# A change to a kernel

A Trainium2 kernel in raw Bass. Each change is traced through the code before it is run; then its result is given, and at the end why.

## The inputs

The reference program's inputs, by name, type and shape:

~~~text
x: float32 [64, 64, 1024]
cond_512: float32 [64, 128]
L0_cond_weights: float32 [4, 64, 64, 3]
L0_cond_biases: float32 [4, 64]
L0_cond_mod_w: float32 [4, 64, 128]
L0_cond_mod_b: float32 [4, 64]
L1_cond_weights: float32 [4, 64, 64, 3]
L1_cond_biases: float32 [4, 64]
L1_cond_mod_w: float32 [4, 64, 128]
L1_cond_mod_b: float32 [4, 64]
L2_cond_weights: float32 [4, 64, 64, 3]
L2_cond_biases: float32 [4, 64]
L2_cond_mod_w: float32 [4, 64, 128]
L2_cond_mod_b: float32 [4, 64]
L3_cond_weights: float32 [4, 64, 64, 3]
L3_cond_biases: float32 [4, 64]
L3_cond_mod_w: float32 [4, 64, 128]
L3_cond_mod_b: float32 [4, 64]
~~~

## The kernel

This version passes the check below. Parts that the changes do not touch are left out, as marked.

~~~python
from contextlib import ExitStack
import numpy as np
import concourse.bass as bass
from concourse import mybir
F32 = mybir.dt.float32
F32R = mybir.dt.float32r
ALU = mybir.AluOpType
ACT = mybir.ActivationFunctionType
IDENT = ACT.Identity
NB, C, L, SD = 64, 64, 1024, 128
NBLK, NLAY, K = 4, 4, 3
NL = NBLK * NLAY
SCALE = 1.0 / float(np.sqrt(C * K ** 2))
EPS = 1e-8
M = L // 2
# ... lines 16 to 20 left out
QS = 4
# ... lines 22 to 24 left out
NQ = NN // QS
V_LEAD, G_LEAD = 7, 4
V_LATE, G_LATE = {0: -3, 2: 1}, {1: 0}
NW = 2
# ... lines 29 to 31 left out
PARTS = (slice(2, 3), slice(0, 2), slice(3, 4))
NPART = len(PARTS)
BUILD = {36: 0, 40: 1}
BUILD_FIRST = {12: 0, 16: 1}
# ... lines 36 to 43 left out
WALL = OFF_W0 + 4 * C
NY, NO, NS_ = 8, 3, 8
YT, OT, ST = 0, NY * C, (NY + NO) * C
NSET = NS_ * C
HEAD = NB + 2 * NL + C
SMALL = HEAD + 7 * K + (8 + 3) * K
# ... lines 50 to 55 stand in the diff
Z_L, Z_R2, Z_R1 = 0, 1, 2
Y_IN, Y_R2, Y_R1, Y_OUT, Y_RX = 0, 1, 2, 3, 4
P_R2, P_R1, P_L, Q_R2, Q_R1, Q_L, B_L, B_R = range(8)
S_R2, S_R1, S_OUT, S_L, S_R = range(5)
ENDS = ((0, 1), (M - 2, M - 1), (M - 1, M))
def blur_table():
    t = np.zeros((2 * C, NJ * K), np.float32)
    for half in range(2):
        for j in range(NJ):
# ... lines 65 to 84 left out
def build(nc, x, ends, pack, taps, w3in, small, sets, out):
    ctx = ExitStack()
    with ctx:
        def sb(name, shape, dt=F32):
            return ctx.enter_context(nc.sbuf_tensor(name, shape, dt))
        def sem(name):
            return ctx.enter_context(nc.semaphore(name))
        ps = ctx.enter_context(nc.psum_tensor("ps", [128, 8, 512], F32))
        pk = sb("pk", [128, NBLK, WALL])
        w3f = sb("w3f", [128, NBLK, 2, C])
        misc = sb("misc", [128, SMALL])
        beta = sb("beta", [128, NB])[:, :]
        w0h = sb("w0h", [128, NW, 4, C], F32R)
        w0l = sb("w0l", [128, NW, 4, C], F32R)
# ... lines 99 to 106 stand in the diff
        names = ["S0", "T1", "bz", "bx", "E1", "E2", "D3", "ub", "sbb", "c3"]
        tab = {n: sb(f"t_{n}", [128, NBLK, NB]) for n in names}
        Bk = sb("Bk", [128, NBLK + 1, NB])
        X = sb("X", [128, NR * GS, XW])
        xh = [sb(f"xh{i}", [128, XW + 1], F32R) for i in range(3)]
        xl = [sb(f"xl{i}", [128, XW + 1], F32R) for i in range(3)]
        zh = [sb(f"zh{i}", [128, M + 4], F32R) for i in range(2)]
        zl = [sb(f"zl{i}", [128, M + 4], F32R) for i in range(2)]
        w3q = sb("w3q", [128, 2, QS, C])
# ... lines 116 to 123 stand in the diff
        xr = sb("xr", [128, 6, NB])
        xe = sb("xe", [128, 6, NB])
        ze = sb("ze", [128, 3, NB])
        yq = sb("yq", [128, 5, NB])
        ye = sb("ye", [128, 8, NB])
        se = sb("se", [128, 5, NB])
# ... lines 130 to 133 left out
        LC = NLAY * C
        scr = sb("scr", [128, LC * (K + 6) + 2 * NJ * C + 8 * C])
# ... lines 136 to 142 left out
        rf = [xcols(LC * (K + 6) + i * NJ * C, NJ * C).rearrange("p (j c) -> p j c", j=NJ) for i in range(2)]
        etmp = xcols(LC * (K + 6) + 2 * NJ * C, 8 * C).rearrange("p (j c) -> p j c", j=8)
# ... lines 145 to 159 left out
        s = {n: sem(f"s_{n}") for n in [
            "c_small", "w3in",
            "w2hi", "w0hi", "wl", "w2l", "w0l", "rp", "rf", "rhi", "rl", "rt", "rdd", "S0", "wsq", "w1t", "w2f", "wa2", "wa", "coef", "w0f", "wb", "w3rest",
            "ws", "wts", "Sp", "sq", "Dp", "var", "rcp", "var0", "sqrt", "e2", "warm",
            "Sp2", "sall", "wsq2", "sq2", "Dp2", "Dp01",
            "bv1", "bp1", "bv2", "bp2", "tabs",
# ... lines 166 to 172 stand in the diff
        s_pack = [sem(f"s_pack{k}") for k in range(NBLK)]
        s_taps = [sem(f"s_taps{k}") for k in range(NBLK)]
        s_sets = [sem(f"s_sets{k}") for k in range(NBLK)]
        NP = NR * GS // 2
        s_in = [sem(f"s_in{i}") for i in range(NP)]
        s_out = [sem(f"s_out{i}") for i in range(NP)]
# ... lines 179 to 186 left out
        def v_at(n):
            if n in V_LATE or n in V_LATE.values():
                return (V_LATE[n] + V_LEAD) // QS if n in V_LATE else None
            q, i = divmod(n + V_LEAD, QS)
            return q if i == 0 and 0 <= q < NQ else None
        def g_at(n):
            if n in G_LATE or n in G_LATE.values():
                return (G_LATE[n] + G_LEAD) // QS if n in G_LATE else None
            q, i = divmod(n + G_LEAD, QS)
# ... lines 196 to 207 left out
        def finished_at(n):
            first = (NBLK - 1) * NB
            start = first + EDGE_SLOT + EDGE_STEPS[-1] + 1
            done, at = [], first
            for i in range(start, n + 1):
                done = list(range(at, min(at + 4, i - 1, NN)))
                at += len(done)
# ... lines 215 to 230 left out
        def build_at(n):
            k, i = n // NB, n % NB
            at = [(0, BUILD_FIRST[n])] if n in BUILD_FIRST else []
            return at + ([(k + 1, BUILD[i])] if i in BUILD and k + 1 < NBLK else [])
# ... lines 235 to 241 left out
        def _(sp):
            def load(n):
                p, use = pair_of(n)
                st, k, b, sl = where(n)
                if use > 1:
                    sp.wait_ge(s_out[p], 32 * (use - 1))
                    if where(n - NR * GS)[1] < NBLK - 1:
                        sp.wait_ge(s["xr"], st - NR + 1)
                if k >= 1:
                    q, made = pair_of(n - NB)
                    sp.wait_ge(s_out[q], 32 * made)
                src = out if k else x
                sp.dma_start(X[:, sl:sl + 2, :], src[b:b + 2].rearrange("b p m -> p b m")).then_inc(s_in[p], 16)
            def store(n):
                p, use = pair_of(n)
                st, k, b, sl = where(n)
                if k < NBLK - 1:
                    sp.wait_ge(s["xnew"], n + 1)
                else:
                    sp.wait_ge(s["oed"], b + 1)
                if n == NN - 1:
                    sp.wait_ge(s["xlast"], 1)
                    sp.dma_start(out[b, :, 0:M // 2], X[:, sl, 0:M // 2]).then_inc(s["olast"], 16)
                    sp.wait_ge(s["xlast"], 2)
                    sp.dma_start(out[b, :, M // 2:XW], X[:, sl, M // 2:XW]).then_inc(s_out[p], 16)
                else:
                    sp.dma_start(out[b], X[:, sl, :]).then_inc(s_out[p], 16)
            sp.dma_start(misc[:, 0:HEAD], small[:, 0:HEAD]).then_inc(s["c_small"], 16)
            sp.dma_start(misc[:, HEAD:SMALL], small[:, HEAD:SMALL]).then_inc(s["coef"], 16)
            sp.dma_start(pk[:, 0, OFF_W2:OFF_WT], pack[0, :, OFF_W2:OFF_WT]).then_inc(s["w2f"], 16)
            sp.dma_start(pk[0:C, 0, OFF_WT + K * C:OFF_W1N], taps[0, 0:C, K * C:OFF_W1N - OFF_WT]).then_inc(s["wa"], 16)
            sp.dma_start(w3f[:, 0, :, :].rearrange("p j c -> p (j c)"), w3in[:, 0:2 * C]).then_inc(s["w3in"], 16)
            sp.dma_start(pk[:, 0, OFF_W0:WALL], taps[0, :, OFF_W0 - PACK:]).then_inc(s["w0f"], 16)
            load(0)
# ... lines 276 to 285 stand in the diff
            for n in range(6, 2 * GS, 2):
                load(n)
            sp.dma_start(w3f[:, 1:, :, :].rearrange("p k j c -> p (k j c)"), w3in[:, 2 * C:]).then_inc(s["w3rest"], 16)
            for n in range(2 * GS, NR * GS, 2):
                load(n)
            for k in range(1, NBLK):
                sp.dma_start(pk[:, k, 0:PACK], pack[k]).then_inc(s_pack[k], 16)
                sp.dma_start(pk[:, k, PACK:WALL], taps[k]).then_inc(s_taps[k], 16)
                if k == 1:
                    sp.dma_start(xe[:, :, :], ends).then_inc(s["xend"], 16)
            for n in range(NN + 4):
                if n < NN and sets_at(n) is not None:
                    k = sets_at(n)
                    sp.wait_ge(s["eto"], k + 1)
                    sp.dma_start(pk[:, k, ST:ST + NSET], sets[k]).then_inc(s_sets[k], 16)
# ... lines 301 to 306 left out
            for n in range(NN - NR * GS, NN, 2):
                p, use = pair_of(n)
                sp.wait_ge(s_out[p], 32 * use)
            sp.wait_ge(s["olast"], 16)
        @block.tensor
        def _(pe):
            fl = ps[:, EP:EP + 2, :].rearrange("p k n -> p (k n)")
            def twice(at, n, a, b, first=True, last=True):
                for h in range(2):
                    m = pe.matmul(fl[h * C:(h + 1) * C, at:at + n], a, b, start=first, stop=last, skip_group_check=True)
# ... lines 317 to 372 left out
            def add(out_ap, a, b, first=False, last=False):
                return pe.matmul(out_ap, a, b, start=first, stop=last, skip_group_check=True)
            def conv0(n):
                k, o = where(n)[1], ps[:, ZP + n % 2, :]
                ah, al, h, l = w0h[:, k % NW], w0l[:, k % NW], xh[n % 3], xl[n % 3]
# ... lines 378 to 380 left out
                for d in range(2):
                    add(o, ah[:, 2 * d:2 * d + 2, :], h[:, d:d + M], first=(d == 0))
# ... lines 383 to 390 left out
            def convg(n):
                q, i, b = n // QS, n % QS, n % 2
                o, h, l = ps[:, OP + b, :], gh[n // 2 % 3][:, b], gl[n // 2 % 3][:, b]
                taps_at = [(2 * j, slice(ZPAD + d, ZPAD + d + M)) for j, d in enumerate((1, 0, -1, -2))]
                if n == NN - 1:
                    pe.wait_ge(s["zlo"], n + 1)
                    pe.wait_ge(s["xnew"], n - 1)
                    for part, name in ((0, "cglast"), (M // 2, "convg")):
                        for j, d in enumerate((1, 0, -1, -2)):
                            c, to = slice(ZPAD + d + part, ZPAD + d + part + M // 2), ps[:, EP if part else OP + b, part:part + M // 2]
                            add(to, h[:, 2 * j:2 * j + 2, :], zh[b][:, c], first=(j == 0))
# ... lines 402 to 406 left out
                if n == 0:
                    pe.wait_ge(s["ghs0"], 2)
                elif i % 2 == 0 or n == 1:
                    pe.wait_ge(s["ghs"], 2 * q + 1 + i // 2)
                if n >= 2:
                    pe.wait_ge(s["xnew"], n - 1)
                for j, c in taps_at:
                    add(o, h[:, j:j + 2, :], zh[b][:, c], first=(j == 0))
                    add(o, h[:, j:j + 2, :], zl[b][:, c])
                if n == 0:
                    pe.wait_ge(s["gl0"], 1)
                elif i % 2 == 0 or n == 1:
                    pe.wait_ge(s["gl"], 2 * q + 1 + i // 2)
# ... lines 420 to 422 left out
            def v_products(q):
                k = STEPS[q * QS // GS][1]
                wh, wl, wd, wdl = w2h[:, k % NW], w2l[:, k % NW], w2d[:, k % NW], w2dl[:, k % NW]
                a = ps[:, VG, :].rearrange("p (o s c) -> p o s c", o=2, s=QS)
                b = ps[:, VG + 1, 0:QS * C].rearrange("p (s c) -> p s c", s=QS)
                left, right = slice(0, 2), slice(2, 4)
                pe.wait_ge(s["w2l"], k + 1)
                if q >= 1:
                    pe.wait_ge(s["gp"], q)
                pe.wait_ge(s["w3h"], q + 1)
                add(a[:, 0], wh[:, left, :], w3h[:, 0], first=True)
                add(a[:, 0], wl[:, left, :], w3h[:, 0])
                add(a[:, 1], wh[:, right, :], w3h[:, 0])
                add(a[:, 1], wl[:, right, :], w3h[:, 0])
                pe.wait_ge(s["w3l"], q + 1)
                add(a[:, 0], wh[:, left, :], w3l[:, :, :])
                add(a[:, 1], wh[:, right, :], w3l[:, :, :])
                pe.wait_ge(s["wl"], k + 1)
                add(a[:, 1], wd[:, left, :], w3h[:, 1])
# ... lines 442 to 480 stand in the diff
                def at(bank, slot, n=1, rows=slice(0, 128)):
                    return ps[rows, bank, slot * NB:(slot + n) * NB]
                top, low = slice(0, C), slice(C, 128)
                if stage == 0:
                    pe.wait_ge(s["xg"], k + 1)
                    pe.wait_ge(s["bv2"], k + 1)
                    for d in range(2):
                        m = mm(at(EP, 0, 3), w0f[:, k, 2 * d:2 * d + 2, :], xe[:, 3 * d:3 * d + 3, :], d == 0, d == 1)
                    m.then_inc(s["zE"], 1)
                elif stage == 1:
# ... lines 491 to 494 left out
                    for to, slot, of, first, last in ((Y_R2, 2, Z_R1, True, False), (Y_R2, 6, Z_R2, False, True),
                                                      (Y_R1, 4, Z_R1, True, True), (Y_OUT, 0, Z_L, True, True)):
                        mm(at(EP + 1, to, 1, top), yt[:, k, slot, :], ze[:, of, :], first, last)
                        mm(at(EP + 1, to, 1, low), yt[:, k, slot + 1, :], ze[:, of, :], first, last)
                    mm(at(EP + 1, Y_RX, 1, top), yt[:, k, 6, :], ze[:, Z_R1, :], True, True)
                    mm(at(EP + 1, Y_RX, 1, low), yt[:, k, 1, :], ze[:, Z_R1, :], True, False)
                    mm(at(EP + 1, Y_IN, 1, top), yt[:, k, 2, :], ze[:, Z_L, :], True, True)
                    mm(at(EP + 1, Y_RX, 1, low), yt[:, k, 5, :], ze[:, Z_R2, :], False, True).then_inc(s["yE"], 1)
                elif stage == 2:
# ... lines 504 to 508 left out
                    mm(at(EP, S_R2, 3), st_[:, k, 0:2, :], ye[:, P_R2:P_L + 1, :], True, False)
                    mm(at(EP, S_R2, 3), st_[:, k, 2:4, :], ye[:, Q_R2:Q_L + 1, :], False, True)
                    mm(at(EP, S_L), st_[:, k, 4:6, :], ye[:, B_L, :], True, True)
                    mm(at(EP, S_R), st_[:, k, 6:8, :], ye[:, B_R, :], True, True).then_inc(s["sE"], 1)
                else:
                    pe.wait_ge(s["se"], k + 1)
                    pe.wait_ge(s["eto"], k + 1)
                    mm(at(EP + 1, LEFT, 1, top), ot[:, k, 0, :], se[:, S_L, :], True, True)
                    mm(at(EP + 1, LEFT, 1, low), ot[:, k, 0, :], se[:, S_OUT, :], True, False)
                    mm(at(EP + 1, RIGHT, 1, top), ot[:, k, 0, :], se[:, S_R2, :], True, False)
                    mm(at(EP + 1, LEFT, 1, low), ot[:, k, 1, :], se[:, S_L, :], False, True)
                    mm(at(EP + 1, RIGHT, 1, top), ot[:, k, 1, :], se[:, S_R1, :], False, True)
                    mm(at(EP + 1, RIGHT, 1, low), ot[:, k, 2, :], se[:, S_R, :], True, True).then_inc(s["oE"], 1)
# ... lines 522 to 525 left out
            pe.wait_ge(s["z0"], 1)
            for n in range(NN):
# ... lines 528 to 536 left out
                if g_at(n) is not None and n not in G_LATE:
                    g_products(g_at(n))
                k, stage = edge_at(n)
                if k is not None and stage < 3:
# ... lines 541 to 545 left out
                if k is not None and stage == 3:
# ... lines 547 to 551 left out
                if v_at(n) is not None:
                    v_products(v_at(n))
        @block.scalar
        def _(act):
# ... lines 556 to 561 left out
            def w2hi(k):
                if k >= NW:
                    act.wait_ge(s["V"], (k - NW + 1) * NB // QS)
                act.activation(w2h[:, k % NW], w2f[:, k], ACT.Copy)
                for h in range(2):
                    ins = act.activation(w2d[h * C:(h + 1) * C, k % NW], w2f[0:C, k], ACT.Copy)
                ins.then_inc(s["w2hi"], 1)
            def w0hi(k):
                if k >= NW:
                    act.wait_ge(s["conv0"], (k - NW + 1) * NB)
                act.activation(w0h[:, k % NW], w0f[:, k], ACT.Copy).then_inc(s["w0hi"], 1)
            def rhi(k):
# ... lines 574 to 581 stand in the diff
            def w2lows():
                act.wait_ge(s["w2l"], 1)
                for h in range(2):
                    ins = act.activation(w2dl[h * C:(h + 1) * C, 0], w2l[0:C, 0].bitcast(F32), ACT.Copy)
                ins.then_inc(s["wl"], 1)
            def root(l, count):
                act.wait_ge(s["rcp"], count)
                act.activation(dall[:, l, :], tmp[:, l, :], ACT.Sqrt).then_inc(s["sqrt"], 1)
            def setup(k, stage):
# ... lines 591 to 597 left out
                elif stage == RECIP:
                    root(slice(0, NLAY), k + NPART)
# ... lines 600 to 602 left out
            def xhi(n):
# ... lines 604 to 612 left out
                act.activation(xh[n % 3][:, 0:XW], X[:, sl, :], ACT.Copy, scale=tab["S0"][:, k, b:b + 1]) \
                    .then_inc(s["xhi"], 1)
            def zhi(n):
# ... lines 616 to 623 left out
                act.activation(zh[n % 2][:, ZPAD:ZPAD + M], ps[:, ZP + n % 2, :], IDENT,
                               bias=tab["bx"][:, k, b:b + 1]).then_inc(s["zhi"], 1)
# ... lines 626 to 630 left out
            def w3hi(q):
                act.wait_ge(s["w3q"], q + 1)
                if q >= 1:
                    act.wait_ge(s["V"], q)
                act.activation(w3h[:, :, :, :], w3q[:, :, :, :], ACT.Copy).then_inc(s["w3h"], 1)
            def vhi(q):
                act.wait_ge(s["vf"], q + 1)
# ... lines 638 to 644 stand in the diff
                    act.wait_ge(s["convg"], 2 * (h - 2))
                src, dst = gp[:, 2 * (h % 2):2 * (h % 2) + 2, :, :], gh[h % 3]
                act.activation(dst[:, :, 0:8:2, :], src, ACT.Copy).then_inc(s["gh"], 1)
                act.activation(dst[C:128, :, 1:8:2, :], src[0:C], ACT.Copy)
                act.activation(dst[0:C, :, 1:6:2, :], src[C:128, :, 1:4, :], ACT.Copy).then_inc(s["ghs"], 1)
            def ghi_first(i):
                act.wait_ge(s["gp0"], i + 1)
                src, dst, of = gp[:, i], gh[0][:, i], "" if i else "0"
                act.activation(dst[:, 0:8:2, :], src, ACT.Copy).then_inc(s["gh" + of], 1)
                odd = act.activation(dst[C:128, 1:8:2, :], src[0:C], ACT.Copy)
                if i:
                    odd = act.activation(dst[0:C, 1:6:2, :], src[C:128, 1:4, :], ACT.Copy)
                odd.then_inc(s["ghs" + of], 1)
# ... lines 658 to 663 left out
            act.activation(ssq[:, 2, :], ps[0:C, EP, 2 * NB:3 * NB], ACT.Square, bias=vec[0:C, 2:3]).then_inc(s["sq2"], 1)
# ... lines 665 to 669 left out
            act.activation(w2h[:, 0], w2f[:, 0], ACT.Copy).then_inc(s["w2hi"], 1)
# ... lines 671 to 674 left out
            act.activation(tab["S0"][:, 0, :], sall[:, 0, :], ACT.Copy).then_inc(s["S0"], 1)
            for h in range(2):
                act.activation(w2d[h * C:(h + 1) * C, 0], w2f[0:C, 0], ACT.Copy)
# ... lines 678 to 681 left out
            for layers in (PARTS[1], PARTS[2]):
                act.activation(var[:, layers, :], ps[:, EP + 1, layers.start * NB:layers.stop * NB]
                               .rearrange("p (l b) -> p l b", b=NB), IDENT, bias=eps[:, 0:1], scale=SCALE * SCALE) \
                    .then_inc(s["var0"], 1)
            act.wait_ge(s["w0f"], 16)
            w0hi(0)
            rhi(0).then_inc(s["rhi"], 1)
            xhi(0)
# ... lines 690 to 696 stand in the diff
            zhi(1)
            ghi_first(1)
            ghi(1)
# ... lines 700 to 709 stand in the diff
                    zhi(n + 1)
                for half in range(2):
                    if n - 1 - half >= 0 and g_at(n - 1 - half) is not None:
                        ghi(2 * g_at(n - 1 - half) + half)
                if v_at(n - 1) is not None:
                    vhi(v_at(n - 1))
                k, stages = setup_at(n)
                for stage in stages:
                    setup(k, stage)
                if v_at(n + 1) is not None:
                    w3hi(v_at(n + 1))
                if where(n)[1] == NBLK - 1:
# ... lines 722 to 728 stand in the diff
                dve.wait_ge(s["dve_set"], chain[0])
            def bc(a, n):
                return a.unsqueeze(2).broadcast_to([a.shape[0], a.shape[1], n])
            fl = ps[:, EP:EP + 2, :].rearrange("p k n -> p (k n)")
            def recip(l, count):
                if count > NPART:
                    dve.wait_ge(s["var"], count - NPART)
                dve.reciprocal(tmp[:, l, :], var[:, l, :]).then_inc(s["rcp"], 1)
            def styles(k):
                dve.tensor_copy(tab["S0"][:, k, :], sall[:, 0, :]).then_inc(s["S0"], 1)
            def newton(l, count):
                dve.wait_ge(s["sqrt"], count)
                a, b, c = tmp[:, l, :], dall[:, l, :], var[:, l, :]
                link(dve.scalar_tensor_tensor(a, b, -0.5 * SCALE, b, ALU.mult, ALU.mult))
                link(dve.tensor_tensor(a, a, c, ALU.mult))
                link(dve.scalar_tensor_tensor(b, a, 1.5 * SCALE, b, ALU.add, ALU.mult))
            def setup(k, stage):
                T = {n: t[:, k, :] for n, t in tab.items()}
                mb, bi = vec[:, 4 * k:4 * k + 4], [vec[:, NL + 4 * k + l:NL + 4 * k + l + 1] for l in range(NLAY)]
                def ch(a):
                    return a.broadcast_to([128, NB])
                if stage == SQUARES:
                    dve.wait_ge(s["wsq"], k + 1)
                    link(dve.tensor_tensor(wsum, wsq[:, :, 0, :], wsq[:, :, 1, :], ALU.add))
                    dve.tensor_tensor(wsum, wsum, wsq[:, :, 2, :], ALU.add).then_inc(s["ws"], 1)
                elif stage == STYLE:
                    dve.wait_ge(s["Sp"], k + 1)
                    link(dve.tensor_tensor(sall, fl[:, 0:4 * NB].rearrange("p (l b) -> p l b", l=NLAY), bc(mb, NB), ALU.add))
# ... lines 757 to 762 left out
                elif stage == RECIP:
                    recip(slice(0, NLAY), k + NPART)
                elif stage == NEWTON:
                    newton(slice(0, NLAY), k + NPART)
                    dve.tensor_tensor(T["E2"], sall[:, 3, :], dall[:, 2, :], ALU.mult).then_inc(s["e2"], 1)
                elif stage == TABLES:
                    link(dve.scalar_tensor_tensor(tmp[:, 0, :], var[:, 0, :], 1.0 / (SCALE * SCALE), dall[:, 0, :],
                                                  ALU.mult, ALU.mult))
                    dve.tensor_tensor(T["T1"], dall[:, 0, :], dall[:, 1, :], ALU.mult)
                    dve.tensor_tensor(T["E1"], sall[:, 2, :], sall[:, 1, :], ALU.mult)
                    link(dve.tensor_tensor(T["bz"], tmp[:, 0, :], ch(bi[0]), ALU.mult))
                    dve.tensor_copy(T["D3"], dall[:, 3, :])
                    link(dve.scalar_tensor_tensor(T["ub"], sall[:, 2, :], 2.0, ch(bi[1]), ALU.mult, ALU.mult))
# ... lines 776 to 778 left out
                elif stage in (R_TAP0, R_TAP1, R_TAP2):
                    t = stage - R_TAP0
                    w = w1T[:, k, t, :].unsqueeze(1).broadcast_to([128, 5, C])
                    link(dve.tensor_tensor(rf[min(t, 1)][:, RJ], w, bc(coef.rearrange("p (j t) -> p j t", t=K)[:, RJ, t], C),
                                           ALU.mult))
                    if t == 1:
                        link(dve.tensor_tensor(rf[0][:, RJ], rf[0][:, RJ], rf[1][:, RJ], ALU.add))
                    elif t == 2:
                        dve.tensor_tensor(rf[0][:, RJ], rf[0][:, RJ], rf[1][:, RJ], ALU.add).then_inc(s["rf"], 1)
                elif stage == SPLIT_W:
                    dve.wait_ge(s["w2hi"], k + 1)
                    dve.wait_ge(s["w0hi"], k + 1)
                    dve.tensor_tensor(w0l[:, k % NW], w0f[:, k], w0h[:, k % NW].bitcast(F32), ALU.subtract).then_inc(s["w0l"], 1)
                    dve.tensor_tensor(w2l[:, k % NW], w2f[:, k], w2h[:, k % NW].bitcast(F32), ALU.subtract).then_inc(s["w2l"], 1)
                    for h in range(2):
                        ins = dve.tensor_tensor(w2dl[h * C:(h + 1) * C, k % NW], w2f[0:C, k], w2h[0:C, k % NW].bitcast(F32), ALU.subtract)
# ... lines 795 to 804 stand in the diff
                    if k >= 1:
                        dve.tensor_tensor(T["bx"], fl[:, NB:2 * NB], T["bz"], ALU.add)
                    link(dve.tensor_tensor(bv[:, 1, :], fl[0:C, 0:NB], T["E2"][0:C], ALU.mult))
                    dve.tensor_tensor(bv[:, 1, :], bv[:, 1, :], T["sbb"][0:C], ALU.add).then_inc(s["bv2"], 1)
                elif stage == BIAS_S:
                    dve.wait_ge(s["bp2"], k + 1)
                    if k < NBLK - 1:
                        dve.wait_ge(s["Sp"], k + 2)
                    link(dve.tensor_tensor(T["c3"], fl[:, 4 * NB:5 * NB], T["D3"], ALU.mult))
                    link(dve.tensor_tensor(beta, T["c3"], ch(bi[3]), ALU.add))
                    link(dve.tensor_scalar(T["c3"], T["c3"], -1.0, None, ALU.mult))
# ... lines 816 to 818 left out
            link(dve.memset(eps[:, :], EPS))
            def xlo(n):
                st, k, b, sl = where(n)
                dve.wait_ge(s["xhi"], n + 1)
                dve.scalar_tensor_tensor(xl[n % 3][:, 0:XW], X[:, sl, :], tab["S0"][:, k, b:b + 1],
                                         xh[n % 3][:, 0:XW].bitcast(F32), ALU.mult, ALU.subtract).then_inc(s["xlo"], 1)
            def zlo(n):
                st, k, b, sl = where(n)
                dve.wait_ge(s["zhi"], n + 1)
                dve.scalar_tensor_tensor(zl[n % 2][:, ZPAD:ZPAD + M], ps[:, ZP + n % 2, :], tab["bx"][:, k, b:b + 1],
                                         zh[n % 2][:, ZPAD:ZPAD + M].bitcast(F32), ALU.add, ALU.subtract) \
                    .then_inc(s["zlo"], 1)
            def xnew(n):
# ... lines 832 to 835 left out
                dve.scalar_tensor_tensor(X[:, sl, 0:M], ps[:, OP + n % 2, :], tab["D3"][:, k, b:b + 1], X[:, sl, 0:M],
                                         ALU.mult, ALU.add).then_inc(s["xnew"], 1)
            def xlast():
# ... lines 839 to 841 left out
                for part, name in ((0, "cglast"), (1, "convg")):
                    dve.wait_ge(s[name], 1 if part == 0 else n + 1)
                    c = slice(M // 2, M) if part else slice(0, M // 2)
                    dve.scalar_tensor_tensor(X[:, sl, c], ps[:, EP if part else OP + n % 2, c], tab["D3"][:, k, b:b + 1], X[:, sl, c],
                                             ALU.mult, ALU.add).then_inc(s["xlast"], 1)
            def vfull(q):
                st, k, b, sl = where(q * QS)
                dve.wait_ge(s["V"], q + 1)
                if q >= 1:
                    dve.wait_ge(s["vl"], q)
                e = tab["E1"][:, k, b:b + QS].unsqueeze(1).unsqueeze(3).broadcast_to([128, 3, QS, C])
                pv = ps[:, VG:VG + 2, :].rearrange("p k (o s c) -> p (k o) s c", s=QS, c=C)[:, 0:3]
                dve.tensor_tensor(vf[:, :, :, :], pv, e, ALU.mult).then_inc(s["vf"], 1)
# ... lines 855 to 872 stand in the diff
                dve.tensor_tensor(dst[:, :, 0:8:2, :], gp[:, 2 * (h % 2):2 * (h % 2) + 2, :, :],
                                  gh[h % 3][:, :, 0:8:2, :].bitcast(F32), ALU.subtract).then_inc(s["glr"], 1)
                dve.wait_ge(s["glr"], h + 1)
                dve.tensor_copy(dst[C:128, :, 1:8:2, :], dst[0:C, :, 0:8:2, :].bitcast(F32))
                dve.tensor_copy(dst[0:C, :, 1:6:2, :], dst[C:128, :, 2:8:2, :].bitcast(F32)).then_inc(s["gl"], 1)
            def edge(k, stage):
                def t(name, n):
                    return tab[name][:, k, :].unsqueeze(1).broadcast_to([128, n, NB])
                def got(bank, n):
                    return ps[:, bank, 0:n * NB].rearrange("p (e s) -> p e s", s=NB)
# ... lines 883 to 901 left out
            def w3first():
                dve.wait_ge(s["w3in"], 16)
                e = tab["E2"][:, 0, 0:QS].unsqueeze(1).unsqueeze(3).broadcast_to([128, 2, QS, C])
                w = w3f[:, 0, :, :].unsqueeze(2).broadcast_to([128, 2, QS, C])
                dve.tensor_tensor(w3q[:, :, :, :], w, e, ALU.mult).then_inc(s["w3q"], 1)
            def w3first_low():
                dve.wait_ge(s["w3h"], 1)
                hi = w3h[:, :, :, :].bitcast(F32)
                dve.tensor_tensor(w3l[:, :, :], w3q[:, 0], hi[:, 0], ALU.subtract)
                dve.tensor_tensor(w3h[C:128, 1], w3q[C:128, 1], hi[C:128, 1], ALU.subtract).then_inc(s["w3l"], 1)
            def glo_first(i):
                of = "" if i else "0"
                dve.wait_ge(s["gh" + of], 1)
                src, hi, dst = gp[:, i], gh[0][:, i], gl[0][:, i]
                dve.tensor_tensor(dst[:, 0:8:2, :], src, hi[:, 0:8:2, :].bitcast(F32), ALU.subtract).then_inc(s["glr" + of], 1)
                dve.wait_ge(s["glr" + of], 1)
                dve.tensor_copy(dst[C:128, 1:8:2, :], dst[0:C, 0:8:2, :].bitcast(F32))
                dve.tensor_copy(dst[0:C, 1:6:2, :], dst[C:128, 2:8:2, :].bitcast(F32)).then_inc(s["gl" + of], 1)
            def first_var(layers):
                lo, hi = 512 + layers.start * NB, 512 + layers.stop * NB
                link(dve.tensor_scalar(var[:, layers, :], fl[:, lo:hi].rearrange("p (l b) -> p l b", b=NB),
                                       SCALE * SCALE, EPS, ALU.mult, ALU.add))
            def first_tables():
                link(dve.scalar_tensor_tensor(T0["ub"], sall[:, 2, :], 2.0, bias0[1], ALU.mult, ALU.mult))
# ... lines 926 to 928 left out
            T0 = {n: t[:, 0, :] for n, t in tab.items()}
            bias0 = [vec[:, NL + l:NL + l + 1].broadcast_to([128, NB]) for l in range(NLAY)]
# ... lines 931 to 933 left out
            for t in range(2):
                w = w1T[:, 0, t, :].unsqueeze(1).broadcast_to([128, 5, C])
                dve.tensor_tensor(rf[t][:, RJ], w, bc(coef.rearrange("p (j t) -> p j t", t=K)[:, RJ, t], C), ALU.mult) \
# ... lines 937 to 948 left out
            dve.tensor_tensor(w2l[:, 0], w2f[:, 0], w2h[:, 0].bitcast(F32), ALU.subtract).then_inc(s["w2l"], 1)
# ... lines 950 to 952 left out
            dve.tensor_tensor(rf[0][:, RJ], rf[0][:, RJ], rf[1][:, RJ], ALU.add).then_inc(s["rf"], 1)
# ... lines 954 to 959 left out
            dve.tensor_tensor(T0["T1"], dall[:, 0, :], dall[:, 1, :], ALU.mult)
            link(dve.scalar_tensor_tensor(tmp[:, 0, :], var[:, 0, :], 1.0 / (SCALE * SCALE), dall[:, 0, :], ALU.mult, ALU.mult))
# ... lines 962 to 964 left out
            gscale(0, slice(0, 1)).then_inc(s["gp0"], 1)
            zlo(0)
            dve.wait_ge(s["gh0"], 1)
            dve.tensor_copy(gh[0][0:C, 0, 1:6:2, :], gh[0][C:128, 0, 2:8:2, :].bitcast(F32)).then_inc(s["ghs0"], 1)
            gscale(0, slice(1, 2)).then_inc(s["gp0"], 1)
            glo_first(0)
            gscale(0, slice(2, 4)).then_inc(s["gp"], 1)
# ... lines 972 to 979 left out
            link(dve.tensor_copy(T0["D3"], dall[:, 3, :]))
# ... lines 981 to 984 left out
            gscale(1).then_inc(s["gp"], 1)
            xlo(4)
            for n in range(2, NN):
# ... lines 988 to 992 left out
                if v_at(n - 1) is not None:
                    vlo(v_at(n - 1))
                if edge_at(n)[0] is not None:
# ... lines 996 to 1005 left out
                for half in range(2):
                    if n - 1 - half >= 0 and g_at(n - 1 - half) is not None:
                        glo(2 * g_at(n - 1 - half) + half)
                if v_at(n) is not None:
                    vfull(v_at(n))
                if g_at(n) is not None:
                    gscale(g_at(n)).then_inc(s["gp"], 1)
            xlast()
        @block.gpsimd
        def _(pool):
            counts, open_ = {"w3q": 1, "w3l": 1, "rp": 2}, {}
            def sig(ins, name="chp", by=1):
                ins.then_inc(s[name], by)
                counts[name] = open_[name] = counts.get(name, 0) + by
# ... lines 1020 to 1023 left out
            def link(ins):
                sig(ins)
                fence()
            def pads(a, cols):
                link(pool.memset(a[:, cols].bitcast(F32), 0.0))
            sig(pool.memset(warm[:, :], 0.0), "warm")
            for a in (zh[0], zh[1], zl[0], zl[1]):
                for cols in (slice(0, ZPAD), slice(ZPAD + M, ZPAD + M + 2)):
# ... lines 1032 to 1040 stand in the diff
            w = w1T[:, 0, 2, :].unsqueeze(1).broadcast_to([128, 5, C])
            c = coef.rearrange("p (j t) -> p j t", t=K)[:, RJ, 2].unsqueeze(2).broadcast_to([128, 5, C])
            link(pool.tensor_tensor(etmp[:, RJ], w, c, ALU.mult))
            sig(pool.tensor_tensor(rf[1][:, RJ], rf[1][:, RJ], etmp[:, RJ], ALU.add), "rp")
            pool.wait_ge(s["rf"], 1)
# ... lines 1046 to 1052 stand in the diff
                    pool.wait_ge(s["e2"], k)
                    pool.wait_ge(s["w3rest"], 16)
                pool.wait_ge(s["w3l"], q)
                e = tab["E2"][:, k, b:b + QS].unsqueeze(1).unsqueeze(3).broadcast_to([128, 2, QS, C])
                w = w3f[:, k, :, :].unsqueeze(2).broadcast_to([128, 2, QS, C])
                sig(pool.tensor_tensor(w3q[:, :, :, :], w, e, ALU.mult), "w3q")
            def w3lo(q):
                pool.wait_ge(s["w3h"], q + 1)
                fence()
                hi = w3h[:, :, :, :].bitcast(F32)
                link(pool.tensor_tensor(w3h[C:128, 1], w3q[C:128, 1], hi[C:128, 1], ALU.subtract))
                sig(pool.tensor_tensor(w3l[:, :, :], w3q[:, 0], hi[:, 0], ALU.subtract), "w3l")
            def build(k, i):
                if i == 0:
# ... lines 1067 to 1071 left out
                    pool.wait_ge(s["rl"], k + 1)
# ... lines 1073 to 1075 left out
                of = (slice(0, NY), slice(NY, NY + NO))[i]
                n = of.stop - of.start
                for t in range(K):
                    w = src[:, t, :].unsqueeze(1).broadcast_to([128, n, C])
                    c = ecoef[:, of, t].unsqueeze(2).broadcast_to([128, n, C])
                    link(pool.tensor_tensor(etmp[:, 0:n] if t else dst, w, c, ALU.mult))
                    if t:
                        sig(pool.tensor_tensor(dst, dst, etmp[:, 0:n], ALU.add), ("ety", "eto")[i] if t == K - 1 else "chp")
                        fence()
            def tap_sums(k):
# ... lines 1086 to 1091 left out
                link(pool.tensor_tensor(wts[:, :, :], wT[:, k, :, 0, :], wT[:, k, :, 1, :], ALU.add))
                sig(pool.tensor_tensor(wts[:, :, :], wts[:, :, :], wT[:, k, :, 2, :], ALU.add), "wts")
            def per_sample(name, k, cols):
                return tab[name][:, k, :].unsqueeze(1).broadcast_to([128, cols, NB])
            def gather(st):
# ... lines 1097 to 1099 left out
                for i, (a, b) in enumerate(ENDS):
                    sig(pool.tensor_copy(xr[:, i:6:3, g * GS:(g + 1) * GS], xv[:, :, a:b + 1].rearrange("p s c -> p c s")),
                        "xr" if i == 2 else "chp")
                fence()
            def ends_ready(k):
# ... lines 1105 to 1107 left out
                else:
# ... lines 1109 to 1112 left out
                    sig(pool.tensor_tensor(xr[C:128, 0:3:2], xr[C:128, 0:3:2], e[C:128], ALU.add))
                    sig(pool.tensor_tensor(xr[C:128, 4], xr[C:128, 4], e[C:128, RIGHT], ALU.add))
                    sig(pool.tensor_tensor(xr[0:C, 3:6:2], xr[0:C, 3:6:2], e[0:C], ALU.add))
                fence()
                ub = tab["ub"][:, k, :]
                sig(pool.tensor_copy(ye[C:128, Q_L], ub[C:128]))
                sig(pool.tensor_scalar(ye[0:C, B_L], ub[0:C], 0.125, None, ALU.mult))
                sig(pool.tensor_scalar(ye[C:128, B_R], ub[C:128], 0.125, None, ALU.mult))
# ... lines 1121 to 1129 left out
                sig(pool.tensor_tensor(ze[:, :, :], ze[:, :, :], per_sample("T1", k, 3), ALU.mult), "ze")
# ... lines 1131 to 1153 left out
            def edge_apply(st):
# ... lines 1155 to 1162 left out
                at, to = xv[C:128, :, 0:M:M - 1], xv[0:C, :, 1:M + 1:M - 1]
# ... lines 1164 to 1168 left out
            def finish(n):
# ... lines 1170 to 1176 left out
                at, to = X[C:128, sl, 0:M:M - 1], X[0:C, sl, 1:M + 1:M - 1]
# ... lines 1178 to 1182 left out
            pool.wait_ge(s["gl0"], 1)
# ... lines 1184 to 1274 left out
~~~

## The check

Each version is built for the chip and then run in the instruction-level simulator with its race detector on. The run must end, and the outputs must be finite and agree with the reference within bounds. A version can fail by a data race, a semaphore race, a deadlock, NaN or inf, wrong values, a read of memory that it has not written, or a refusal by the build. The simulator fills memory that was never written with NaN and refuses most reads of bytes that still belong to an earlier tile.

## Change 1, to the kernel above

~~~diff
--- before.py
+++ after.py
@@ -50,6 +50,7 @@
 LT = {2: 0, 0: 1, 3: 2}
 NJ = 7
 RJ = slice(1, 6)
+HJ, H_LAST, H_EXTRA = slice(2, 7), 1, slice(0, 8, 7)
 ALLBLUR = [1, 6, 15, 20, 15, 6, 1]
 ZP, OP, VG, EP = 0, 2, 4, 6
 LEFT, RIGHT = 0, 1
@@ -99,8 +100,8 @@
         w2h = sb("w2h", [128, NW, 4, C], F32R)
         w2l = sb("w2l", [128, NW, 4, C], F32R)
         w2d = sb("w2d", [128, NW, 4, C], F32R)
-        rh = sb("rh", [128, NW, NJ, C], F32R)
-        rl = sb("rl", [128, NW, NJ, C], F32R)
+        rh = sb("rh", [128, NW, NJ + 1, C], F32R)
+        rl = sb("rl", [128, NW, NJ + 1, C], F32R)
         w2dl = sb("w2dl", [128, NW, 4, C], F32R)
         rd = sb("rd", [128, NW, NJ, C], F32R)
         rdl = sb("rdl", [128, NW, NJ, C], F32R)
@@ -116,8 +117,8 @@
         w3h = sb("w3h", [128, 2, QS, C], F32R)
         w3l = sb("w3l", [128, QS, C], F32R)
         vf = sb("vf", [128, 3, QS, C])
-        vh = sb("vh", [128, 4, QS, C], F32R)
-        vl = sb("vl", [128, 2, QS, C], F32R)
+        vh = sb("vh", [128, 5, QS, C], F32R)
+        vl = sb("vl", [128, 3, QS, C], F32R)
         gp = sb("gp", [128, QS, 4, C])
         gh = [sb(f"gh{i}", [128, QS // 2, 8, C], F32R) for i in range(3)]
         gl = [sb(f"gl{i}", [128, QS // 2, 8, C], F32R) for i in range(3)]
@@ -166,7 +167,7 @@
             "z0", "bx0", "idle",
             "xhi", "xlo", "conv0", "zhi", "zlo", "convg", "cglast", "xnew", "xlast", "olast",
             "xb", "oed", "ety", "eto",
-            "w3q", "w3h", "w3l", "V", "vf", "vh", "vh2", "vl", "G", "gp0", "gp", "gh0", "ghs0", "glr0", "gl0", "gh", "ghs", "glr", "gl",
+            "w3q", "w3h", "w3l", "V", "vf", "vh", "vh2", "vl", "vends", "G", "gx", "gp0", "gp", "gh0", "ghs0", "glr0", "gl0", "gh", "ghs", "glr", "gl",
             "xend", "xr", "xg", "zE", "zv", "ze", "yE", "yv", "ye", "sE", "sv", "se", "oE", "ov", "en",
             "eap",
             "dve_set", "chp"]}
@@ -276,10 +277,13 @@
             load(2)
             sp.wait_ge(s["rhi"], 1)
             for h in range(2):
-                sp.dma_start(rd[h * C:(h + 1) * C, 0, RJ].bitcast(F32), rh[0:C, 0, RJ].bitcast(F32)).then_inc(s["rdd"], 16)
+                sp.dma_start(rd[h * C:(h + 1) * C, 0, RJ].bitcast(F32), rh[0:C, 0, HJ].bitcast(F32)).then_inc(s["rdd"], 16)
             sp.wait_ge(s["rl"], 1)
             for h in range(2):
-                sp.dma_start(rdl[h * C:(h + 1) * C, 0, RJ].bitcast(F32), rl[0:C, 0, RJ].bitcast(F32)).then_inc(s["rdd"], 16)
+                sp.dma_start(rdl[h * C:(h + 1) * C, 0, RJ].bitcast(F32), rl[0:C, 0, HJ].bitcast(F32)).then_inc(s["rdd"], 16)
+            for a in (rh, rl):
+                sp.dma_start(a[:, 0, H_EXTRA].bitcast(F32), a[:, 0, 2:4].bitcast(F32)).then_inc(s["rdd"], 16)
+                sp.dma_start(a[C:128, 0, H_LAST].bitcast(F32), a[0:C, 0, NJ - 1].bitcast(F32)).then_inc(s["rdd"], 16)
             load(4)
             sp.dma_start(pk[C:128, 0, OFF_WT:OFF_W1N], taps[0, C:128, 0:OFF_W1N - OFF_WT]).then_inc(s["wb"], 16)
             sp.dma_start(pk[:, 0, OFF_W1N:OFF_W0], taps[0, :, OFF_W1N - PACK:OFF_W0 - PACK]).then_inc(s["wb"], 16)
@@ -442,39 +446,35 @@
                 add(a[:, 1], wdl[:, left, :], w3h[:, 1], last=True)
                 add(b, wd[:, right, :], w3h[:, 1], first=True)
                 add(b, wdl[:, right, :], w3h[:, 1], last=True).then_inc(s["V"], 1)
-            def g_pairs():
-                for jw in range(NJ - 1):
-                    for sg in range(4):
-                        for o in range(3):
-                            if 4 * sg - 2 * o - 6 == 2 * jw - 8:
-                                sr = 3 - sg
-                                yield jw, o, ps[:, VG + sr // 2, sr % 2 * QS * C:(sr % 2 + 1) * QS * C], sr // 2, o < 2 and (jw, sg) != (0, 0)
             def g_products(q):
                 k = STEPS[q * QS // GS][1]
                 h, l, d, dl = rh[:, k % NW], rl[:, k % NW], rd[:, k % NW], rdl[:, k % NW]
+                outer, fifth, inner, split = (ps[:, VG + i // 2, i % 2 * QS * C:(i % 2 + 1) * QS * C] for i in range(4))
+                pairs = ((inner, 4, 0), (inner, 3, 1), (fifth, 5, 1))
+                alone = ((inner, 1, 4), (fifth, 3, 4), (split, 0, 3))
                 pe.wait_ge(s["rl"], k + 1)
                 pe.wait_ge(s["vh"], q + 1)
-                seen = set()
-                for jw, o, at, bank, both in g_pairs():
-                    if both:
-                        add(at, h[:, jw:jw + 2, :], vh[:, o, :, :], first=bank not in seen)
-                        add(at, l[:, jw:jw + 2, :], vh[:, o, :, :])
-                        seen.add(bank)
+                for i, (at, j, o) in enumerate(pairs):
+                    add(at, h[:, j:j + 2, :], vh[:, o, :, :], first=i in (0, 2))
+                    add(at, l[:, j:j + 2, :], vh[:, o, :, :])
                 pe.wait_ge(s["vl"], q + 1)
-                for jw, o, at, bank, both in g_pairs():
-                    if both:
-                        add(at, h[:, jw:jw + 2, :], vl[:, o, :, :])
+                for at, j, o in pairs:
+                    add(at, h[:, j:j + 2, :], vl[:, o, :, :])
                 if k == 0:
                     if q == 0:
-                        pe.wait_ge(s["rdd"], 64)
+                        pe.wait_ge(s["rdd"], 128)
                 else:
                     pe.wait_ge(s["rt"], k)
-                for jw, o, at, bank, both in g_pairs():
-                    if not both:
-                        add(at, d[:, jw:jw + 2, :], vh[:, o + 1, :, :], first=bank not in seen)
-                        m = add(at, dl[:, jw:jw + 2, :], vh[:, o + 1, :, :])
-                        seen.add(bank)
-                m.then_inc(s["G"], 1)
+                for at, j, o in alone:
+                    add(at, d[:, j:j + 2, :], vh[:, o, :, :])
+                    add(at, dl[:, j:j + 2, :], vh[:, o, :, :])
+                add(split, h[:, 6:8, :], vh[:, 0, :, :])
+                add(split, l[:, 6:8, :], vh[:, 0, :, :])
+                add(split, h[:, 6:8, :], vl[:, 0, :, :])
+                add(outer, h[:, 0:2, :], vh[:, 2, :, :])
+                add(outer, l[:, 0:2, :], vh[:, 2, :, :])
+                pe.wait_ge(s["vends"], q + 1)
+                add(outer, h[:, 0:2, :], vl[:, 2, :, :]).then_inc(s["G"], 1)
             def edge(k, stage):
                 def mm(out_ap, w, a, first, last):
                     return pe.matmul(out_ap, w, a, start=first, stop=last, skip_group_check=True)
@@ -574,8 +574,10 @@
                 act.wait_ge(s["rf"], k + 1)
                 if k >= NW:
                     act.wait_ge(s["G"], (k - NW + 1) * NB // QS)
-                return act.activation(rh[:, k % NW, RJ], rf[0][:, RJ], ACT.Copy)
+                return act.activation(rh[:, k % NW, HJ], rf[0][:, RJ], ACT.Copy)
             def rdouble(k):
+                act.activation(rh[:, k % NW, H_EXTRA], rf[0][:, 1:3], ACT.Copy)
+                act.activation(rh[C:128, k % NW, H_LAST], rf[0][0:C, NJ - 2], ACT.Copy)
                 for h in range(2):
                     ins = act.activation(rd[h * C:(h + 1) * C, k % NW, RJ], rf[0][0:C, RJ], ACT.Copy)
                 ins.then_inc(s["rhi"], 1)
@@ -638,7 +640,12 @@
                 if q >= 1:
                     act.wait_ge(s["G"], q)
                 act.activation(vh[:, 0:2, :, :], vf[:, 0:2, :, :], ACT.Copy).then_inc(s["vh"], 1)
-                act.activation(vh[0:C, 2:4, :, :], vf[0:C, 1:3, :, :], ACT.Copy).then_inc(s["vh2"], 1)
+                act.activation(vh[C:128, 2, :, :], vf[0:C, 2, :, :], ACT.Copy)
+                act.activation(vh[0:C, 2:5, :, :], vf[0:C, 0:3, :, :], ACT.Copy).then_inc(s["vh2"], 1)
+            def vends(q):
+                act.wait_ge(s["vl"], q + 1)
+                act.activation(vl[0:C, 2, :, :], vl[0:C, 0, :, :].bitcast(F32), ACT.Copy)
+                act.activation(vl[C:128, 2, :, :], vh[C:128, 4, :, :].bitcast(F32), ACT.Copy).then_inc(s["vends"], 1)
             def ghi(h):
                 act.wait_ge(s["gp"], h // 2 + 1)
                 if h >= 3:
@@ -690,7 +697,9 @@
             root(PARTS[1], 2)
             vhi(0)
             xhi(1)
+            vends(0)
             zhi(0)
+            act.wait_ge(s["z0"], 1)
             ghi_first(0)
             w3hi(1)
             xhi(2)
@@ -700,10 +709,13 @@
             vhi(1)
             root(PARTS[2], 3)
             zhi(2)
+            vends(1)
             xhi(3)
             xhi(4)
             w3hi(2)
             for n in range(2, NN):
+                if n > 2 and v_at(n - 2) is not None:
+                    vends(v_at(n - 2))
                 if n + 3 < NN:
                     xhi(n + 3)
                 if n + 1 < NN:
@@ -722,7 +734,7 @@
                     xb(n)
         @block.vector
         def _(dve):
-            chain = [0]
+            chain, scaled = [0], [0]
             def link(ins):
                 chain[0] += 1
                 ins.then_inc(s["dve_set"], 1)
@@ -795,10 +807,12 @@
                     ins.then_inc(s["wl"], 1)
                 elif stage == SPLIT_R:
                     dve.wait_ge(s["rhi"], k + 1)
-                    dve.tensor_tensor(rl[:, k % NW, RJ], rf[0][:, RJ], rh[:, k % NW, RJ].bitcast(F32), ALU.subtract).then_inc(s["rl"], 1)
+                    dve.tensor_tensor(rl[:, k % NW, HJ], rf[0][:, RJ], rh[:, k % NW, HJ].bitcast(F32), ALU.subtract).then_inc(s["rl"], 1)
+                    dve.tensor_tensor(rl[:, k % NW, H_EXTRA], rf[0][:, 1:3], rh[:, k % NW, H_EXTRA].bitcast(F32), ALU.subtract)
+                    dve.tensor_tensor(rl[C:128, k % NW, H_LAST], rf[0][0:C, NJ - 2], rh[0:C, k % NW, NJ - 1].bitcast(F32), ALU.subtract)
                     for h in range(2):
                         ins = dve.tensor_tensor(rdl[h * C:(h + 1) * C, k % NW, RJ], rf[0][0:C, RJ],
-                                                rh[0:C, k % NW, RJ].bitcast(F32), ALU.subtract)
+                                                rh[0:C, k % NW, HJ].bitcast(F32), ALU.subtract)
                     ins.then_inc(s["rt"], 1)
                 elif stage == BIAS_U:
                     dve.wait_ge(s["bp1"], k + 1)
@@ -855,18 +869,25 @@
             def vlo(q):
                 hi = vh[:, :, :, :].bitcast(F32)
                 dve.wait_ge(s["vh"], q + 1)
-                dve.tensor_tensor(vl[:, :, :, :], vf[:, 0:2], hi[:, 0:2], ALU.subtract)
+                dve.tensor_tensor(vl[:, 0:2], vf[:, 0:2], hi[:, 0:2], ALU.subtract)
                 dve.wait_ge(s["vh2"], q + 1)
-                dve.tensor_tensor(vh[C:128, 2:4], vf[0:C, 1:3], hi[0:C, 2:4], ALU.subtract).then_inc(s["vl"], 1)
+                dve.tensor_tensor(vh[C:128, 3:5], vf[0:C, 1:3], hi[0:C, 3:5], ALU.subtract).then_inc(s["vl"], 1)
             def gscale(q, part=None):
                 st, k, b, sl = where(q * QS)
                 dve.wait_ge(s["G"], q + 1)
                 if q >= 1:
                     dve.wait_ge(s["ghs"], 2 * q)
                 pg = ps[:, VG:VG + 2, :].rearrange("p k (o s c) -> p s (k o) c", s=QS, c=C)
-                t1 = tab["T1"][:, k, b:b + QS].unsqueeze(2).unsqueeze(3).broadcast_to([128, QS, 4, C])
                 c = part or slice(0, QS)
-                return dve.tensor_tensor(gp[:, c], pg[:, c], t1[:, c], ALU.mult)
+                t1 = tab["T1"][:, k, b:b + QS].unsqueeze(2).unsqueeze(3).broadcast_to([128, QS, 4, C])[:, c]
+                top, low = slice(0, C), slice(C, 128)
+                dve.tensor_tensor(gp[:, c, 1:4], pg[:, c, 1:4], t1[:, :, 1:4], ALU.mult).then_inc(s["gx"], 1)
+                scaled[0] += 2
+                dve.tensor_tensor(gp[top, c, 0], pg[low, c, 0], t1[low, :, 0], ALU.mult)
+                dve.wait_ge(s["gx"], scaled[0] - 1)
+                dve.tensor_tensor(gp[top, c, 1], gp[top, c, 1], gp[top, c, 3], ALU.add).then_inc(s["gx"], 1)
+                dve.wait_ge(s["gx"], scaled[0])
+                return dve.tensor_tensor(gp[top, c, 3], pg[top, c, 0], t1[top, :, 0], ALU.mult)
             def glo(h):
                 dve.wait_ge(s["gh"], h + 1)
                 dst = gl[h % 3]
@@ -1032,9 +1053,12 @@
                     pads(a, cols)
             for a in gh + gl:
                 link(pool.memset(a[0:C, :, 7, :].bitcast(F32), 0.0))
+            link(pool.memset(gp[C:128, :, 0, :], 0.0))
             sig(pool.memset(ye[0:C, Q_R1, :], 0.0), "z0")
-            for a in (rh, rl, rd, rdl):
-                link(pool.memset(a[:, :, 0:NJ:NJ - 1, :].bitcast(F32), 0.0))
+            for a in (rh, rl):
+                link(pool.memset(a[0:C, :, H_LAST, :].bitcast(F32), 0.0))
+            for a in (rd, rdl):
+                link(pool.memset(a[:, :, 0, :].bitcast(F32), 0.0))
             pool.wait_ge(s["coef"], 16)
             pool.wait_ge(s["w1t"], 16)
             pool.wait_ge(s["rp"], 2)
@@ -1046,7 +1070,7 @@
             pool.wait_ge(s["w0hi"], 1)
             sig(pool.tensor_tensor(w0l[:, 0], w0f[:, 0], w0h[:, 0].bitcast(F32), ALU.subtract), "w0l")
             pool.wait_ge(s["rhi"], 1)
-            sig(pool.tensor_tensor(rl[:, 0, RJ], rf[0][:, RJ], rh[:, 0, RJ].bitcast(F32), ALU.subtract), "rl")
+            sig(pool.tensor_tensor(rl[:, 0, HJ], rf[0][:, RJ], rh[:, 0, HJ].bitcast(F32), ALU.subtract), "rl")
             def w3s(q):
                 st, k, b, sl = where(q * QS)
                 if k >= 1:
~~~

### Trace

1. Hunks in order.
 - Constants: `HJ` = slots 2..6, `H_LAST` = 1, `H_EXTRA` = slots 0 and 7.
 - `rh`, `rl` grow to 8 slots; `vh` to 5, `vl` to 3. New semaphores `vends`, `gx`.
 - SP: `rd`/`rdl` sources move to `HJ`; four more DMAs fill `H_EXTRA` and `H_LAST`, on `rdd`.
 - PE: `g_pairs` is removed and `g_products` rewritten, banks VG and VG+1.
 - ACT: `rhi`, `rdouble`, `vhi`, new `vends`, a wait on `z0`.
 - DVE: SPLIT_R, `vlo`, `gscale` in four instructions.
 - Pool: memsets of `gp[C:128, :, 0, :]`, `H_LAST` top, `rd`/`rdl` slot 0; `rl` for block 0 moves to `HJ`.

2. Does the new product list compute the old sums? The old condition gives jw = 2·sg − o + 1, with old slots 0 and 6 zero and sr = 3 − sg.
 - sr 2 (`inner`): o0 jw3, o1 jw2, alone o2 jw1. The new `(inner, 4, 0)`, `(inner, 3, 1)`, `(inner, 1, 4)` match, since rh slots shift by one and `vh` slot 4 is tap 2.
 - sr 1 (`fifth`): o1 jw4 and alone o2 jw3 match `(fifth, 5, 1)`, `(fifth, 3, 4)`. Old o0 jw5 gave rf5·vf0 in the top half only.
 - sr 3 (`split`): old o0 jw1 gave rf1·vf0 on top and rf2·vf0 below; alone o1 jw0 gave rf1top·vf1top below.
 - sr 0 (`outer`): old alone o2 jw5 gave rf5top·vf2top on top, zero below.

3. New `h[:, 6:8]` holds rf5 and rf2, so `split` gets rf5·vf0 on top and rf2·vf0 plus `(split, 0, 3)` below. `h[:, 0:2]` holds rf1, and a column block that is zero on top and rf5top below. With `vh[:, 2]` = [vf0top; vf2top], `outer` top is rf1top·vf0top + rf1bottom·vf2top, and its lower half is rf5top·vf2top. Is rf1bottom·vf0bottom lost? The passing code's alone term (jw0, o1) used only rf1top·vf1top, although vf1's lower half is used in the other pairs. That is right only if rf1's lower half is zero, so both rf1bottom terms vanish.

4. Reassembly in `gscale`: `gp[:, c, 1:4]` takes slots 1..3; `gp[top, c, 0]` takes `pg[low, c, 0]`, which is old outer; `gp[top, 1] += gp[top, 3]` adds rf5·vf0 to fifth; `gp[top, 3]` then takes `pg[top, c, 0]`, the rf1 product. `gp[C:128, :, 0, :]` is zero, as old outer's lower half was. The one new scale is `t1[low]` for a value that belonged to the top; `twice` writes both halves alike and `rdouble` treats halves as copies of one channel set, which points to equal T1 halves.

5. `gx` counting. First call: the first instruction makes 1, `scaled` becomes 2, wait 1; the add makes 2, wait 2. Second call: 3, wait 3; 4, wait 4. Only DVE increments it and each wait precedes the next increment. The read of `gp[top, 3]` is finished before its overwrite. The Trainium skill's Vector engine page warns that a same-engine read after write needs a semaphore; both dependent steps have one. Inputs: one PSUM operand each, or two SBUF operands starting at partition 0. The legality suspicion closes.

6. PSUM bits. `first=i in (0, 2)`: i = 0 is `inner` in VG+1, i = 2 is `fifth` in VG. `split` and `outer` are first written later in the same banks with clear bits, so they overwrite, as the Trainium skill's PSUM page states for a matmul without the first flag. Columns are disjoint halves of 256. `v_products` reuses the banks only after `gp` reaches q, and `gscale` signals it on its fourth instruction. Closed.

7. Weights, block 0. SP DMAs on `rdd`: 2 + 2 + 4 = 8, times 16 = 128, matching `pe.wait_ge(s["rdd"], 128)`. The pairs before that wait use slots 3..6 only, all in `HJ`. Slots 0, 1, 7 are read afterwards. `H_LAST` top is zeroed by Pool before its `rl` signal, on which PE waits. `rd` slots used are 0..4: 0 memset, 1..4 written by the DMA. The DMA sources are 2..3 and 6, disjoint from destinations 0, 7 and 1.

8. Later blocks: `rdouble` writes extras before `rhi`; SPLIT_R writes extras of `rl` before `rt`; PE waits `rt` ≥ k before reading them. Overwrites sit behind `G` in `rhi`. The input quadrants in the `H_LAST` subtraction match (both at 0).

9. `vh`/`vl`. ACT fills 0:2, `vh[C:128, 2]`, `vh[0:C, 2:5]`, then `vh2`; DVE fills `vh[C:128, 3:5]` from `hi[0:C, 3:5]` = taps 1 and 2, then `vl`. PE reads slots 2, 3, 4 after `vl`. `vends(q)` waits `vl` ≥ q + 1 and copies `vl[0:C, 0]` and `vh[C:128, 4]`, the low parts for slot 2's two halves. PE waits `vends` before the last matmul. The next `vhi` waits `G` ≥ q, which follows `vends`, and `vlo` waits that `vh`; overwrites are ordered.

10. `gp[C:128, :, 0]` first read: `ghi_first(0)`, behind `act.wait_ge(s["z0"], 1)`; the memset is linked before the `z0` signal. DVE's read in `glo_first` waits `gh0`, after it.

11. Does `vends` count once per q? `v_at(0)` = 1, `v_at(2)` = 2, `v_at(5)` = 3, ... `v_at(245)` = 63. Prologue: 0 and 1. Loop: n = 2 is excluded by `n > 2`, n = 4 gives 2, n = 7 gives 3, n = 247 gives 63. In order, 64 calls.

12. Could ACT's new waits deadlock? In the steady loop `vlo(3)` runs at DVE n = 6 and ACT waits at the head of n = 7; `g_products(3)` is at PE n = 8. For q = 2: `vlo` at DVE n = 3, `vends` at ACT n = 4, `G` at PE n = 4. No cycle in the printed order.

13. Prologue: `vends(0)` stands before `zhi(0)`; DVE reaches `zlo(0)` only after `gscale(0)`, which needs `vl`. `vends(1)` stands after `zhi(2)` and before `xhi(3)`. PE's `g_products(1)`, at n = 1, now needs `zhi(2)`, hence `conv0(2)` issued earlier; DVE must run `vlo(1)` before `xlo(3)`. Those lines (528 to 536 and 972 to 984) are left out, so this stays undecided.

14. Space: `rh` and `rl` add 512 bytes each per slot pair of NW = 2, `vh` 1024, `vl` 1024: 3 KiB per partition. The total cannot be formed.

15. Weighing: the algebra, flags, counts and first writers all close. The riskiest new access is the last matmul's `vl[:, 2]`, closed by `pe.wait_ge(s["vends"], q + 1)`; the residual risk is a prologue deadlock at `vends(1)`. A pass is forecast.

Verdict before the run: it passes the check (chance of passing: 73 in 100).

### Result

The version passed the check. It also gave the right result on a Trainium2 chip.

## Why change 1 passed

A near version failed with a data race:

~~~text
RaceCondition: Single-core race (core 0)
WRITE(gp) without proper synchronization with prior op READ(gp) which is DVE instruction #33, but this WRITE is only synchronized with DVE instructions through #31.
Prior Instruction I-13857 : DVE TensorTensor wait:S[s_gx]>=1 out=[dt.float32@gp_set+64:[[1024, 64], [1, 64]]] in=[dt.float32@gp_set+64:[[1024, 64], [1, 64]], dt.float32@gp_set+192:[[1024, 64], [1, 64]]] op=AluOpType.add 
Current Instruction I-13858 : DVE TensorTensor out=[dt.float32@gp_set+192:[[1024, 64], [1, 64]]] in=[dt.float32@ps_set+2048:[[4096, 64], [1, 64]], dt.float32@t_T1_set:[[256, 64], [1, 1], [0, 64]]] op=AluOpType.mult  update:S[s_gp0]++1
~~~

From that version to this one:

~~~diff
--- before.py
+++ after.py
@@ -883,8 +883,9 @@
                 top, low = slice(0, C), slice(C, 128)
                 dve.tensor_tensor(gp[:, c, 1:4], pg[:, c, 1:4], t1[:, :, 1:4], ALU.mult).then_inc(s["gx"], 1)
-                scaled[0] += 1
+                scaled[0] += 2
                 dve.tensor_tensor(gp[top, c, 0], pg[low, c, 0], t1[low, :, 0], ALU.mult)
+                dve.wait_ge(s["gx"], scaled[0] - 1)
+                dve.tensor_tensor(gp[top, c, 1], gp[top, c, 1], gp[top, c, 3], ALU.add).then_inc(s["gx"], 1)
                 dve.wait_ge(s["gx"], scaled[0])
-                dve.tensor_tensor(gp[top, c, 1], gp[top, c, 1], gp[top, c, 3], ALU.add)
                 return dve.tensor_tensor(gp[top, c, 3], pg[top, c, 0], t1[top, :, 0], ALU.mult)
             def glo(h):
~~~

The place most easily broken is the tail of `gscale`. The add reads `gp[top, c, 3]`, and the returned multiply then overwrites that slot with `pg[top, c, 0]` scaled.

This version lets the add increment `gx`, and `dve.wait_ge(s["gx"], scaled[0])` stands between the two. With `scaled[0] += 2`, the first call waits for 1 before the add and for 2 before the overwrite; the second call waits for 3 and 4.

The near version spent its one wait before the add. Its message names that pair: the add I-13857, with `wait:S[s_gx]>=1`, reads `gp_set+192`; I-13858 writes `gp_set+192` and is ordered only through DVE instruction #31, while the add is #33. The `s_gp0` update places it in a one-sample call, and the add's wait for 1 and its offset `gp_set+64` make it the first of the two.

The deciding rule comes from the message: program order on DVE does not order this write after that read. The Vector engine page measures stale same-engine reads after writes; it does not measure this write after read, so what the near version would do on a chip is not shown here.

The regrouped sums also hold: `fifth`'s missing product sits in `split`'s top half and is added back by that add, and `outer`'s last matmul waits for `vends`.

The trace in hindsight. The forecast was right. Step 5 decided it: it counts `gx` as 1, 2, 3, 4 and closes the overwrite with "The read of `gp[top, 3]` is finished before its overwrite", exactly the pair in the near message. 

Step 3's zero lower half of rf1 and step 4's equal T1 halves were inferences whose defining lines are left out; the matching outputs, in the simulator and on the chip, support both for the test's inputs. Step 13 left the start-up order of `vends(1)` undecided because its lines are left out; the run ended, so there was no deadlock. Step 14's unformed space total is settled by the build.

To carry over. When one Vector instruction is split into several that reuse a slot in place, check that a wait or an explicit drain orders the overwriting instruction after the one reading the old value (here the read increments `gx` and the overwrite waits for that count), as well as checking the wait before the read.
